# A change to a kernel

A Trainium2 kernel in Tile. Each change is traced through the code before it is run; then its result is given, and at the end why.

## The inputs

From the reference program:

~~~python
kernel_name = 'mk_cond_resid_d2_seqx_r8_4ef627'
~~~

The reference program's inputs, by name, type and shape:

~~~text
x: float32 [64, 32, 512]
itok_B_0_15: int32 [64]
itok_Bx16_0_63: int32 [64, 16]
itok_B_207_1644: int32 [64]
L0_cond_weights: float32 [16, 32, 32]
L1_cond_Wq: float32 [4096, 512]
L1_cond_Wk: float32 [1024, 512]
L1_cond_Wv: float32 [1024, 512]
L1_cond_Wo: float32 [512, 4096]
L1_cond_q_norm_w: float32 [128]
L1_cond_k_norm_w: float32 [128]
L1_cond_k_cache: float32 [64, 32, 8, 128]
L1_cond_v_cache: float32 [64, 32, 8, 128]
~~~

## The kernel

This version passes the check below.

~~~python
import math
from contextlib import ExitStack
import numpy as np
import concourse.bass as bass
import concourse.tile as tile
from concourse import mybir
from concourse.masks import make_identity
from concourse._compat import with_exitstack
F32 = mybir.dt.float32
I32 = mybir.dt.int32
AF = mybir.ActivationFunctionType
ALU = mybir.AluOpType
AX = mybir.AxisListType
PSUM = bass.MemoryType.PSUM
DRAM = bass.MemoryType.DRAM
P = 128
B, S, HID = 64, 32, 512
D, HQ, HK = 128, 32, 8
REP = HQ // HK
PAGES, PSIZE, NPP = 64, 32, 16
L = NPP * PSIZE
LK = L + S
NCOND = 16
BT = P // S
NT = B // BT
NHH = 2
GH = HK // NHH
QH = GH * REP
KC = HID // P
VC = L // P
THETA = 10000.0
EPS = 1e-6
SCALE = 1.0 / math.sqrt(D)
NEG = -1e30
PSLOT = P // PSIZE
TWO_PI = 2.0 * math.pi
C1 = 6.28125
C2 = float((np.float32(TWO_PI - C1).view(np.uint32) & np.uint32(0xFFFFF000)).view(np.float32))
C3 = TWO_PI - C1 - C2
ROUND = 12582912.0
PI_IN = 3.1415925
ZROW = PAGES * PSIZE
DIRECT = 2 * BT
PIECES = PAGES * PSIZE // P
WARM = 24
TRIG = 2
DEN_LOW, DEN_HIGH = 1e-15, 1e15
@with_exitstack
def cond_resid_paged_attention_kernel(
    ctx: ExitStack,
    tc: tile.TileContext,
    x: bass.AP,
    cond: bass.AP,
    lens: bass.AP,
    lens_row: bass.AP,
    pages: bass.AP,
    pages_v: bass.AP,
    w_cond: bass.AP,
    wq: bass.AP,
    wk: bass.AP,
    wv: bass.AP,
    wo: bass.AP,
    qn_w: bass.AP,
    kn_w: bass.AP,
    kt: bass.AP,
    vc: bass.AP,
    inv_freq: bass.AP,
    out: bass.AP,
):
    nc = tc.nc
    HD = D // 2
    const = ctx.enter_context(tc.tile_pool(name="const", bufs=1))
    dram = ctx.enter_context(tc.tile_pool(name="dram", bufs=1, space=DRAM))
    whole = ExitStack()
    whole.enter_context(tc.manual_schedule(engines={mybir.EngineType.SP}))
    opening = ExitStack()
    opening.enter_context(tc.manual_schedule())
    cond_sb = const.tile([P, NT], I32, tag="cond", name="cond_sb")
    nc.sync.dma_start(cond_sb, cond)
    lens_sb = const.tile([P, NT], I32, tag="lens", name="lens_sb")
    nc.scalar.dma_start(lens_sb, lens)
    freq = const.tile([P, HD], F32, tag="freq", name="freq")
    nc.scalar.dma_start(freq, inv_freq.partition_broadcast(P))
    norm_w = {}
    for name, src in (("q", qn_w), ("k", kn_w)):
        norm_w[name] = const.tile([P, D], F32, tag=f"norm_{name}", name=f"norm_{name}")
        nc.scalar.dma_start(norm_w[name], src.partition_broadcast(P))
    pages_sb = const.tile([B, NPP], I32, tag="pages", name="pages_sb")
    nc.scalar.dma_start(pages_sb, pages)
    lens_all_i = const.tile([P, B], I32, tag="lens_all_i", name="lens_all_i")
    nc.scalar.dma_start(lens_all_i, lens_row.partition_broadcast(P))
    part_i = const.tile([P, 1], I32, tag="part_i", name="part_i")
    nc.gpsimd.iota(part_i, pattern=[[0, 1]], base=0, channel_multiplier=1)
    ident = const.tile([P, P], F32, tag="ident", name="ident")
    make_identity(nc, ident)
    row_i = const.tile([P, 1], I32, tag="row_i", name="row_i")
    nc.vector.tensor_scalar(row_i, part_i, S - 1, None, ALU.bitwise_and)
    row = const.tile([P, 1], F32, tag="row", name="row")
    nc.vector.tensor_copy(row, row_i)
    cond_idx = const.tile([P, NT], I32, tag="cond_idx", name="cond_idx")
    nc.vector.tensor_scalar(cond_idx, cond_sb, float(S), row, ALU.mult, ALU.add)
    part = const.tile([P, 1], F32, tag="part", name="part")
    nc.vector.tensor_copy(part, part_i)
    v_idx = const.tile([P, B, VC], I32, tag="v_idx", name="v_idx")
    valid = const.tile([P, DIRECT, VC], F32, tag="valid", name="valid")
    v_row = const.tile([P, DIRECT * VC], I32, tag="v_row", name="v_row")
    pos = const.tile([P, NT], F32, tag="pos", name="pos")
    lens_all = const.tile([P, B], F32, tag="lens_all", name="lens_all")
    cos = const.tile([P, NT, HD], F32, tag="cos", name="cos")
    sin = const.tile([P, NT, HD], F32, tag="sin", name="sin")
    half_pi = const.tile([P, 1], F32, tag="half_pi", name="half_pi")
    minus_half = const.tile([P, GH], F32, tag="minus_half", name="minus_half")
    rden = const.tile([P, NHH * NT * BT, GH], F32, tag="rden", name="rden")
    key_no = {}
    def positions():
        nc.vector.memset(half_pi, math.pi / 2)
        nc.vector.memset(minus_half, -0.5)
        nc.vector.tensor_copy(pos, lens_sb)
        nc.vector.tensor_scalar(pos, pos, row, None, ALU.add)
    def angles(t0, tmp):
        t1 = t0 + TRIG
        n = TRIG * HD
        ang, turns, red = (tmp[:, i, :] for i in range(3))
        nc.vector.tensor_tensor(
            ang.rearrange("p (t f) -> p t f", f=HD),
            freq.unsqueeze(1).to_broadcast([P, TRIG, HD]),
            pos[:, t0:t1].unsqueeze(2).to_broadcast([P, TRIG, HD]),
            ALU.mult,
        )
        nc.vector.tensor_scalar(turns, ang, 1.0 / TWO_PI, ROUND, ALU.mult, ALU.add)
        nc.vector.tensor_scalar(turns, turns, ROUND, None, ALU.subtract)
        nc.vector.scalar_tensor_tensor(red, turns, -C1, ang, ALU.mult, ALU.add)
        nc.vector.scalar_tensor_tensor(red, turns, -C2, red, ALU.mult, ALU.add)
        nc.vector.scalar_tensor_tensor(red, turns, -C3, red, ALU.mult, ALU.add)
        nc.vector.tensor_scalar(red, red, PI_IN, -PI_IN, ALU.min, ALU.max)
        nc.scalar.activation(sin[:, t0:t1, :].rearrange("p t f -> p (t f)"), red, AF.Sin)
        nc.scalar.activation(turns, red, AF.Abs)
        nc.scalar.activation(
            cos[:, t0:t1, :].rearrange("p t f -> p (t f)"),
            turns,
            AF.Sin,
            bias=half_pi,
            scale=-1.0,
        )
    def keys_there(to, n):
        for c in range(VC):
            nc.vector.tensor_scalar(to[:, :, c], lens_all[:, 0:n], key_no[c], None, ALU.is_gt)
    def cached_rows(pages_at):
        row2 = const.tile([P, 1], F32, tag="row2", name="row2")
        nc.vector.tensor_scalar(row2, row, float(NHH), None, ALU.mult)
        nc.vector.tensor_scalar(
            v_row,
            pages_at[:, 0 : DIRECT * VC],
            float(PSIZE * NHH),
            row2,
            ALU.mult,
            ALU.add,
        )
        nc.vector.tensor_copy(lens_all, lens_all_i)
        for c in range(VC):
            key_no[c] = const.tile([P, 1], F32, tag=f"key{c}", name=f"key{c}")
            nc.vector.tensor_scalar_add(key_no[c], part, float(c * P))
        keys_there(valid, DIRECT)
    def table_rows(pages_at, there, at):
        keys_there(there.rearrange("p (b c) -> p b c", c=VC), B)
        past = const.tile([P, 1], F32, tag="past", name="past")
        nc.vector.tensor_scalar_add(past, row, -float(ZROW))
        nc.vector.tensor_scalar(at, pages_at, float(PSIZE), past, ALU.mult, ALU.add)
        nc.vector.tensor_tensor(at, at, there, ALU.mult)
        nc.vector.tensor_scalar_add(
            v_idx.rearrange("p b c -> p (b c)"), at, float(ZROW)
        )
    x1t_d = [
        dram.tile([P, KC * P], F32, tag=f"x1t_d{t}", name=f"x1t_d{t}") for t in range(NT)
    ]
    v_tab = [
        dram.tile([ZROW + 1, GH * (D + 1)], F32, tag=f"v_tab{hh}", name=f"v_tab{hh}")
        for hh in range(NHH)
    ]
    acc_d = [dram.tile([P, HID], F32, tag=f"acc_d{t}", name=f"acc_d{t}") for t in range(NT)]
    def run(exact):
        with ExitStack() as pools:
            steps_of(exact, pools)
    def steps_of(exact, pools):
        def pool(name, bufs, **kw):
            return pools.enter_context(
                tc.tile_pool(name=f"{name}_{int(exact)}", bufs=bufs, **kw)
            )
        wpool = pool("weights", 1)
        kv = pool("kv", 1 if exact else 2)
        act = pool("act", 2)
        work = pool("work", 2)
        small = pool("small", 4)
        if exact:
            ps_s = pool("ps_s", 1, space=PSUM)
            ps_t = pool("ps_t", 2, space=PSUM)
            ps_o = pool("ps_o", 2, space=PSUM)
            ps_p = pool("ps_p", 2, space=PSUM)
        else:
            ps_s = pool("ps_s", 2, space=PSUM)
            ps_o = pool("ps_o", 2, space=PSUM)
            ps_p = pool("ps_p", BT, space=PSUM)
        uid = f"x{int(exact)}"
        v_bufs = [
            wpool.tile([P, VC, GH, D + 1], F32, tag=f"v{i}", name=f"v{i}_{uid}")
            for i in range(2)
        ]
        vn_bufs = [
            wpool.tile([P, GH, D + 1], F32, tag=f"vn{i}", name=f"vn{i}_{uid}")
            for i in range(2)
        ]
        wt = {}
        def load_w(kind, hh, g=0):
            if kind == "q":
                src = wq[:, (hh * QH + g * REP) * D : (hh * QH + (g + 1) * REP) * D]
            elif kind == "o":
                src = wo[(hh * QH + g * REP) * D : (hh * QH + (g + 1) * REP) * D, :]
            else:
                src = (wk if kind == "k" else wv)[:, hh * GH * D : (hh + 1) * GH * D]
            t = wpool.tile(
                [P, 4, 512], F32, tag=f"w{kind}{g}", name=f"w{kind}{g}_{hh}_{uid}"
            )
            wt[kind, hh, g] = t
            if kind == "o" and not exact:
                src = src.rearrange("(h j p) e -> h p j e", h=REP, p=S)
                for h in range(REP):
                    nc.sync.dma_start(t[h * S : (h + 1) * S, :, :], src[h])
                return
            nc.sync.dma_start(t, src.rearrange("(c p) e -> p c e", p=P))
        def load_cond_weights(t):
            w_sel = work.tile([P, S], F32, tag="w_sel", name=f"w_sel_{t}_{uid}")
            nc.gpsimd.indirect_dma_start(
                out=w_sel,
                out_offset=None,
                in_=w_cond,
                in_offset=bass.IndirectOffsetOnAxis(ap=cond_idx[:, t : t + 1], axis=0),
            )
            return w_sel
        def load_x(t):
            xt = work.tile([P, HID], F32, tag="acc", name=f"xt_{t}_{uid}", bufs=3)
            nc.sync.dma_start(xt, x[t * P : (t + 1) * P, :])
            return xt, load_cond_weights(t)
        last_k = []
        def load_k(hh, b):
            k_raw = kv.tile([P, NPP, GH, PSIZE], F32, tag="k_t", name=f"k_t_{hh}_{b}_{uid}")
            with ExitStack() as order:
                if exact and last_k:
                    order.enter_context(tc.issue_after(last_k[0]))
                _, page = nc.values_load_multi_w_load_instructions(
                    pages_sb[b : b + 1, :],
                    engines=[mybir.EngineType.SP],
                    min_val=0,
                    max_val=PAGES - 1,
                    skip_runtime_bounds_check_because="a block table names pages of the cache",
                )
            for j in range(NPP):
                ins = nc.sync.dma_start(
                    k_raw[:, j, :, :].rearrange("p g r -> p (g r)"),
                    kt[hh, bass.ds(page[j], 1)].rearrange("o d e -> (o d) e"),
                )
            last_k[:] = [ins.ins]
            return k_raw
        def mask_v(b, c, raw):
            v_t, ok = v_bufs[b % 2], valid[:, b, c : c + 1]
            nc.vector.tensor_scalar(v_t[:, c, :, 0:D], raw, ok, None, ALU.mult)
            nc.vector.tensor_copy(v_t[:, c, :, D], ok.to_broadcast([P, GH]))
        def load_v(hh, b):
            v_t = v_bufs[b % 2]
            if not exact and not hh and b < DIRECT:
                if b < BT:
                    own = wpool.tile([P, VC, GH, D], F32, tag=f"wo{b}", name=f"raw_{b}")
                for c in range(VC):
                    if b < BT:
                        raw = own[:, c, :, :]
                    else:
                        raw = work.tile([P, GH, D], F32, tag="raw", name=f"raw_{b}_{c}")
                    nc.gpsimd.indirect_dma_start(
                        out=raw.rearrange("p g d -> p (g d)"),
                        out_offset=None,
                        in_=vc,
                        in_offset=bass.IndirectOffsetOnAxis(
                            ap=v_row[:, b * VC + c : b * VC + c + 1], axis=0
                        ),
                    )
                    if b:
                        mask_v(b, c, raw)
                return v_t if b else (v_t, own)
            for c in range(VC):
                nc.gpsimd.indirect_dma_start(
                    out=v_t[:, c, :, :].rearrange("p g d -> p (g d)"),
                    out_offset=None,
                    in_=v_tab[hh],
                    in_offset=bass.IndirectOffsetOnAxis(ap=v_idx[:, b, c : c + 1], axis=0),
                )
            return v_t
        staged = []
        def table_piece(hh, i):
            st = work.tile([P, GH, D + 1], F32, tag="raw", name=f"tab{hh}_{i}")
            nc.vector.memset(st[:, :, D : D + 1], 1.0)
            nc.sync.dma_start(
                st[:, :, 0:D],
                vc.rearrange("(p k h) (g d) -> h k p g d", p=P, h=NHH, g=GH)[hh, i],
            )
            staged.append((hh, i, st))
        def store_piece():
            hh, i, st = staged.pop()
            nc.sync.dma_start(
                v_tab[hh][0:ZROW, :].rearrange("(p k) e -> k p e", p=P)[i],
                st.rearrange("p g d -> p (g d)"),
            )
        def zero_row(hh):
            zeros = work.tile([1, GH * (D + 1)], F32, tag="raw", name=f"zeros{hh}")
            nc.vector.memset(zeros, 0.0)
            nc.sync.dma_start(v_tab[hh][ZROW : ZROW + 1, :], zeros)
        class Step:
            def __init__(self, n):
                self.n, self.hh, self.t = n, n // NT, n % NT
                self.name = f"{n}_{uid}"
                self.qt = {}
        def x1_a(st, mix=True):
            nonlocal x_next
            t = st.t
            if st.hh:
                st.acc = work.tile([P, HID], F32, tag="acc", name=f"acc_{st.name}", bufs=3)
                nc.sync.dma_start(st.acc, acc_d[t])
                st.x1t = work.tile([P, KC, P], F32, tag="x1t", name=f"x1t_{st.name}", bufs=1)
                nc.sync.dma_start(st.x1t.rearrange("p c q -> p (c q)"), x1t_d[t])
                return
            st.acc, w_sel = x_next
            st.bd = bd = work.tile([P, P], F32, tag="bd", name=f"bd_{st.name}")
            nc.gpsimd.memset(bd, 0.0)
            for i in range(BT):
                blk = slice(i * S, (i + 1) * S)
                nc.vector.tensor_copy(bd[blk, blk], w_sel[blk, :])
            if mix:
                x1_c(st)
            if t + 1 < NT and exact:
                x_next = load_x(t + 1)
        def x1_c(st):
            pm = ps_p.tile([P, 512], F32, tag="pp", name=f"pmix_{st.name}")
            nc.tensor.matmul(pm, st.bd, st.acc, start=True, stop=True)
            nc.vector.tensor_tensor(st.acc, pm, st.acc, ALU.add)
        def x1_b(st):
            if st.hh:
                return
            pm = ps_p.tile([P, KC, P], F32, tag="pp", name=f"px1t_{st.name}")
            for c in range(KC):
                nc.tensor.transpose(pm[:, c, :], st.acc[:, c * P : (c + 1) * P], ident)
            st.x1t = work.tile([P, KC, P], F32, tag="x1t", name=f"x1t_{st.name}", bufs=1)
            nc.scalar.copy(st.x1t, pm)
            nc.sync.dma_start(x1t_d[st.t], st.x1t.rearrange("p c q -> p (c q)"))
        def rot_tables(st):
            st.rot = {}
            c, s = cos[:, st.t, :], sin[:, st.t, :]
            for name, w in norm_w.items():
                cw = work.tile(
                    [P, 2, HD],
                    F32,
                    tag=f"cw_{name}",
                    name=f"cw_{name}_{st.name}",
                    bufs=1,
                )
                sw = work.tile(
                    [P, 2, HD],
                    F32,
                    tag=f"sw_{name}",
                    name=f"sw_{name}_{st.name}",
                    bufs=1,
                )
                w1, w2 = w[:, 0:HD], w[:, HD:D]
                nc.gpsimd.tensor_tensor(cw[:, 0, :], w1, c, ALU.mult)
                nc.gpsimd.tensor_tensor(cw[:, 1, :], w2, c, ALU.mult)
                nc.vector.scalar_tensor_tensor(
                    sw[:, 0, :], w2, -1.0, s, ALU.mult, ALU.mult
                )
                nc.gpsimd.tensor_tensor(sw[:, 1, :], w1, s, ALU.mult)
                st.rot[name] = cw, sw
        def project(st, w, name):
            pp = ps_p.tile([P, 512], F32, tag="pp", name=name)
            for c in range(KC):
                nc.tensor.matmul(
                    pp, st.x1t[:, c, :], w[:, c, :], start=(c == 0), stop=(c == KC - 1)
                )
            return pp
        def norm_rope(st, pp, name, kind):
            cw, sw = st.rot[kind]
            p4 = pp.rearrange("p (h e f) -> p h e f", h=4, e=2)
            sq = work.tile([P, 4, D], F32, tag="w2", name=f"sq_{name}", bufs=1)
            nc.scalar.activation(
                sq.rearrange("p h d -> p (h d)"), pp, AF.Square, scale=1.0 / math.sqrt(D)
            )
            ms = small.tile([P, 4], F32, tag="ms", name=f"ms_{name}")
            nc.vector.tensor_reduce(ms, sq, AX.X, ALU.add)
            nc.vector.tensor_scalar_add(ms, ms, EPS)
            rs = small.tile([P, 4], F32, tag="rs", name=f"rs_{name}")
            nc.gpsimd.tensor_tensor(rs, ms, minus_half, ALU.pow)
            r = work.tile([P, 4, 2, HD], F32, tag="w1", name=f"rope_{name}")
            u = work.tile([P, 4, 2, HD], F32, tag="w2", name=f"ropeu_{name}", bufs=1)
            nc.vector.tensor_tensor(
                r.rearrange("p h e f -> p h (e f)"),
                pp.rearrange("p (h d) -> p h d", h=4),
                cw.rearrange("p e f -> p (e f)").unsqueeze(1).to_broadcast([P, 4, D]),
                ALU.mult,
            )
            for e in range(2):
                nc.vector.tensor_tensor(
                    u[:, :, e, :],
                    p4[:, :, 1 - e, :],
                    sw[:, e, :].unsqueeze(1).to_broadcast([P, 4, HD]),
                    ALU.mult,
                )
            nc.vector.tensor_tensor(r, r, u, ALU.add)
            rd = r.rearrange("p h e f -> p h (e f)")
            nc.vector.tensor_tensor(
                rd, rd, rs.unsqueeze(2).to_broadcast([P, 4, D]), ALU.mult
            )
            return rd
        def transposed(rd, name):
            pt = ps_p.tile([P, 4, P], F32, tag="pp", name=f"pt_{name}")
            for h in range(4):
                nc.tensor.transpose(pt[:, h, :], rd[:, h, :], ident)
            return pt
        def k_a(st):
            if st.n or exact:
                rot_tables(st)
            name = f"k_{st.name}"
            pp = project(st, wt["k", st.hh, 0], f"pp_{name}")
            st.k_rope = norm_rope(st, pp, name, "k")
        def k_b(st):
            pt = transposed(st.k_rope, f"k_{st.name}")
            st.kn = act.tile([P, GH, P], F32, tag="kn", name=f"kn_{st.name}")
            nc.scalar.copy(st.kn, pt)
        def v_a(st):
            pp = project(st, wt["v", st.hh, 0], f"pp_v_{st.name}")
            st.vn = vn_bufs[st.n % 2]
            nc.scalar.copy(st.vn[:, :, 0:D], pp.rearrange("p (g d) -> p g d", g=GH))
        def q_a(st, g):
            name = f"q_{st.name}_{g}"
            pp = project(st, wt["q", st.hh, g], f"pp_{name}")
            st.qt[g] = norm_rope(st, pp, name, "q")
        def q_b(st, g):
            pt = transposed(st.qt[g], f"q_{st.name}_{g}")
            qt = act.tile([P, BT, REP, S], F32, tag=f"qt{g}", name=f"qt_{st.name}_{g}")
            nc.scalar.copy(
                qt.rearrange("p b h s -> p h b s"),
                pt.rearrange("p h (b s) -> p h b s", b=BT),
            )
            st.qt[g] = qt
        def out_proj(st):
            po = ps_p.tile([P, HID], F32, tag="pp", name=f"pout_{st.name}")
            for i in range(QH):
                nc.tensor.matmul(
                    po,
                    st.ot[:, i, :],
                    wt["o", st.hh, i // 4][:, i % 4, :],
                    start=(i == 0),
                    stop=(i == QH - 1),
                )
            nc.vector.tensor_tensor(st.acc, po, st.acc, ALU.add)
            if exact or st is steps[-1]:
                store(st)
        def store(st):
            nc.sync.dma_start(
                out[st.t * P : (st.t + 1) * P, :] if st.hh else acc_d[st.t], st.acc
            )
        def new_ot(st):
            st.ot = act.tile([P, QH, P], F32, tag="ot", name=f"ot_{st.name}", bufs=1)
        class Batch:
            def __init__(self, st, bt):
                self.st, self.bt = st, bt
                self.n = st.n * BT + bt
                self.name = f"{st.name}_{bt}"
                self.b = st.t * BT + bt
                self.k_raw = load_k(st.hh, self.b)
                self.k, self.pr = {}, {}
            def load_values(self):
                self.v_t = load_v(self.st.hh, self.b)
        last = {}
        def queries(ba, g):
            return ba.st.qt[g][:, ba.bt].rearrange("p h s -> p (h s)")
        def head_keys(ba, g):
            k = work.tile([P, NPP, PSIZE], F32, tag="kh", name=f"kh_{ba.name}_{g}", bufs=4)
            last["dve"] = nc.vector.tensor_copy(k, ba.k_raw[:, :, g, :]).ins
            ba.k[g] = k.rearrange("p j r -> p (j r)")
        def scores(ba, g):
            ps = ps_s.tile([P, VC, P], F32, tag="ps", name=f"ps_{ba.name}_{g}")
            for c in range(VC):
                nc.tensor.matmul(
                    ps[:, c, :],
                    ba.k[g][:, c * P : (c + 1) * P],
                    queries(ba, g),
                    start=True,
                    stop=True,
                )
            pr = work.tile([P, VC, P], F32, tag="pr", name=f"pr_{ba.name}_{g}", bufs=3)
            last["act"] = nc.scalar.activation(pr, ps, AF.Exp, scale=SCALE).ins
            ba.pr[g] = pr
        def new_scores(st):
            ps = ps_p.tile([P, GH, P], F32, tag="pp", name=f"psn_{st.name}")
            for g in range(GH):
                for bt in range(BT):
                    own = slice(bt * S, (bt + 1) * S)
                    nc.tensor.matmul(
                        ps[own, g, :],
                        st.kn[:, g, own],
                        st.qt[g][:, bt].rearrange("p h s -> p (h s)"),
                        start=True,
                        stop=True,
                    )
            st.pn = work.tile([P, GH, P], F32, tag="pn", name=f"pn_{st.name}", bufs=1)
            nc.scalar.activation(st.pn, ps, AF.Exp, scale=SCALE)
        def new_values(st, g0):
            if g0 == 0:
                st.nv = work.tile(
                    [P, BT, GH, D + 1], F32, tag="nv", name=f"nv_{st.name}", bufs=1
                )
            pv = [
                ps_p.tile([P, 2, D + 1], F32, tag="pp", name=f"pnv_{st.name}_{g0}_{bt}")
                for bt in range(BT)
            ]
            for i in range(2):
                for bt in range(BT):
                    own = slice(bt * S, (bt + 1) * S)
                    nc.tensor.matmul(
                        pv[bt][:, i, :],
                        st.pn[own, g0 + i, :],
                        st.vn[own, g0 + i, :],
                        start=True,
                        stop=True,
                    )
            for bt in range(BT):
                nc.scalar.copy(st.nv[:, bt, g0 : g0 + 2, :], pv[bt])
        def values(ba, g):
            if g % 2 == 0:
                ba.po = ps_o.tile([P, 2, D + 1], F32, tag="po", name=f"po_{ba.name}_{g}")
            for c in range(VC):
                nc.tensor.matmul(
                    ba.po[:, g % 2, :],
                    ba.pr[g][:, c, :],
                    ba.v_t[:, c, g, :],
                    start=(c == 0),
                    stop=(c == VC - 1),
                )
            if g == 0:
                ba.o = work.tile([P, GH, D], F32, tag="o", name=f"o_{ba.name}", bufs=1)
            if g % 2:
                both = slice(g - 1, g + 1)
                t = ba.st.nv[:, ba.bt, both, :]
                nc.vector.tensor_tensor(t, ba.po, t, ALU.add)
                rd = rden[:, ba.n, both]
                nc.vector.reciprocal(rd, t[:, :, D])
                nc.vector.tensor_tensor(
                    ba.o[:, both, :],
                    t[:, :, 0:D],
                    rd.unsqueeze(2).to_broadcast([P, 2, D]),
                    ALU.mult,
                )
        def turn(ba):
            nc.vector.transpose(
                ba.st.ot[:, :, ba.bt * S : (ba.bt + 1) * S],
                ba.o.rearrange("p g (j d) -> p (g j) d", d=S),
            )
        def exact_batch(ba, key_no):
            st, bt = ba.st, ba.bt
            ba.load_values()
            vn_b = kv.tile([S, GH, D + 1], F32, tag="vn_b", name=f"vn_b_{ba.name}")
            nc.gpsimd.dma_start(vn_b, st.vn[bt * S : (bt + 1) * S, :, :])
            mask = kv.tile([P, LK], F32, tag="mask", name=f"mask_{ba.name}")
            nc.vector.tensor_scalar(
                mask, key_no, lens_all[:, ba.b : ba.b + 1], NEG, ALU.is_ge, ALU.mult
            )
            for g in range(GH):
                name = f"{ba.name}_{g}"
                q = queries(ba, g)
                ps = ps_s.tile([P, LK], F32, tag="ps", name=f"ps_{name}")
                nc.tensor.matmul(
                    ps[:, 0:L], q, ba.k_raw[:, :, g, :], start=True, stop=True
                )
                nc.tensor.matmul(
                    ps[:, L:LK],
                    q,
                    st.kn[:, g, bt * S : (bt + 1) * S],
                    start=True,
                    stop=True,
                )
                p = work.tile([P, LK], F32, tag="sm", name=f"sm_{name}")
                nm = small.tile([P, 1], F32, tag="nm", name=f"nm_{name}")
                nc.vector.tensor_tensor_reduce(
                    p, ps, mask, -SCALE, 3.0e38, ALU.add, ALU.min, nm
                )
                den = small.tile([P, 1], F32, tag="den", name=f"den_{name}")
                nc.scalar.activation(p, p, AF.Exp, bias=nm, scale=-1.0, accum_out=den)
                rd = small.tile([P, 1], F32, tag="rd", name=f"rd_{name}")
                nc.vector.reciprocal(rd, den)
                nc.vector.tensor_scalar(p, p, rd, None, ALU.mult)
                pt = ps_t.tile([P, VC, P], F32, tag="pt", name=f"ppt_{name}")
                for c in range(VC):
                    nc.tensor.transpose(pt[:, c, :], p[:, c * P : (c + 1) * P], ident)
                po = ps_o.tile([P, 2, P], F32, tag="po", name=f"po_{name}")
                nc.tensor.transpose(po[0:S, 1, :], p[:, L:LK], ident)
                pts = work.tile([P, VC + 1, P], F32, tag="pts", name=f"pts_{name}")
                nc.scalar.copy(pts[:, 0:VC, :], pt)
                nc.scalar.copy(pts[0:S, VC, :], po[0:S, 1, :])
                o = po[:, 0, :]
                for c in range(VC):
                    nc.tensor.matmul(
                        o, ba.v_t[:, c, g, 0:D], pts[:, c, :], start=(c == 0), stop=False
                    )
                nc.tensor.matmul(
                    o, vn_b[:, g, 0:D], pts[0:S, VC, :], start=False, stop=True
                )
                nc.vector.tensor_copy(
                    st.ot[:, g * REP : (g + 1) * REP, bt * S : (bt + 1) * S],
                    o.rearrange("p (h s) -> p h s", h=REP),
                )
        steps = [Step(n) for n in range(NHH * NT)]
        x_next = load_x(0)
        if exact:
            nc.gpsimd.memset(vn_bufs[0], 0.0)
            nc.gpsimd.memset(vn_bufs[1], 0.0)
            key_no = wpool.tile([P, LK], F32, tag="key_no", name="key_no")
            key_no_i = work.tile([P, LK], I32, tag="sm", name="key_no_i")
            nc.gpsimd.iota(key_no_i, pattern=[[1, LK]], base=0, channel_multiplier=0)
            nc.vector.tensor_copy(key_no, key_no_i)
            nc.vector.memset(key_no[:, L:LK], -1e9)
            for st in steps:
                if st.t == 0:
                    load_w("k", st.hh)
                    load_w("v", st.hh)
                    for g in range(GH):
                        load_w("q", st.hh, g)
                        load_w("o", st.hh, g)
                x1_a(st)
                x1_b(st)
                k_a(st)
                k_b(st)
                v_a(st)
                for g in range(GH):
                    q_a(st, g)
                    q_b(st, g)
                new_ot(st)
                for bt in range(BT):
                    exact_batch(Batch(st, bt), key_no)
                out_proj(st)
            return
        first, second = steps[0:2]
        load_w("q", 0, 0)
        load_w("k", 0)
        load_w("v", 0)
        load_w("q", 0, 1)
        batch = Batch(first, 0)
        load_w("q", 0, 2)
        x_second = load_x(1)
        load_w("q", 0, 3)
        later = Batch(first, 1)
        warm = ps_p.tile([P, P], F32, tag="pp", name="warm")
        for _ in range(WARM):
            nc.tensor.matmul(warm, ident, ident, start=True, stop=True)
        pages_at = work.tile([P, B * VC], I32, tag="pr", name="pages_at", bufs=3)
        nc.scalar.dma_start(pages_at, pages_v)
        positions()
        trig = work.tile([P, 3, TRIG * HD], F32, tag="trig", name="trig0", bufs=1)
        angles(0, trig)
        x1_a(first, mix=False)
        x1_c(first)
        x1_b(first)
        rot_tables(first)
        cached_rows(pages_at)
        nc.vector.memset(vn_bufs[0][:, :, D : D + 1], 1.0)
        nc.vector.memset(vn_bufs[1][:, :, D : D + 1], 1.0)
        trig = work.tile([P, 3, TRIG * HD], F32, tag="trig", name="trig1", bufs=1)
        angles(TRIG, trig)
        rows_at = work.tile([P, 2, B * VC], F32, tag="pr", name="rows_at", bufs=3)
        table_rows(pages_at, rows_at[:, 0, :], rows_at[:, 1, :])
        q_a(first, 0)
        k_a(first)
        batch.v_t, raw = load_v(0, 0)
        head_keys(batch, 0)
        head_keys(batch, 1)
        v_a(first)
        head_keys(batch, 2)
        head_keys(batch, 3)
        q_a(first, 1)
        q_b(first, 0)
        k_b(first)
        x_next = x_second
        x1_a(second, mix=False)
        for c in range(VC):
            mask_v(0, c, raw[:, c, :, :])
        q_a(first, 2)
        scores(batch, 0)
        q_a(first, 3)
        q_b(first, 1)
        scores(batch, 1)
        values(batch, 0)
        x1_c(second)
        q_b(first, 2)
        scores(batch, 2)
        x1_b(second)
        head_keys(later, 0)
        head_keys(later, 1)
        v_a(second)
        q_b(first, 3)
        scores(batch, 3)
        new_scores(first)
        later.load_values()
        new_values(first, 0)
        values(batch, 1)
        new_values(first, 2)
        head_keys(later, 2)
        head_keys(later, 3)
        values(batch, 2)
        opening.close()
        def pieces(st):
            do = {
                0: (x1_a,),
                2: (x1_b,),
                4: (k_a, (q_a, 0)),
                5: ((q_a, 1),),
                6: (v_a, k_b, (q_b, 0)),
                8: ((q_a, 2), (q_b, 1)),
                10: ((q_a, 3), (q_b, 2)),
                13: ((q_b, 3),),
            }
            if st is second:
                do[6] = (k_b, (q_b, 0))
            return do
        valued, turned = (batch, GH - 1), batch
        new_ot(first)
        batch, later = later, Batch(first, 2)
        x_next = load_x(2)
        i_table = 0
        for st in steps:
            if st.n:
                new_ot(st)
            ahead = steps[st.n + 1] if st.n + 1 < len(steps) else None
            fill = pieces(ahead) if ahead else {}
            for bt in range(0 if st.n else 1, BT):
                this = batch
                for g in range(GH):
                    slot = bt * GH + g
                    scores(this, g)
                    if slot == 0:
                        new_scores(st)
                    if slot in (1, 2):
                        new_values(st, 2 * (slot - 1))
                    for piece in fill.get(slot, ()):
                        if isinstance(piece, tuple):
                            piece[0](ahead, piece[1])
                        else:
                            piece(ahead)
                    if slot == 3:
                        out_proj(steps[st.n - 1])
                        if st.n + 1 < NT // TRIG:
                            tmp = work.tile(
                                [P, 3, TRIG * HD], F32, tag="trig", name=f"trig_{st.n}", bufs=1
                            )
                            with tc.issue_after(last["dve"]), tc.issue_after(last["act"]):
                                angles((st.n + 1) * TRIG, tmp)
                    if slot == 5 and st.n:
                        store(steps[st.n - 1])
                    if slot == 6 and 0 < st.n and st.n + 2 < NT:
                        x_next = load_x(st.n + 2)
                    for i in range(len(staged)):
                        store_piece()
                    if st.n < 2 and i_table < PIECES and g != 2:
                        table_piece(0, i_table)
                        i_table += 1
                    if 4 <= st.n < 12 and slot in (5, 9):
                        table_piece(1, 2 * (st.n - 4) + slot // 8)
                    if st.n in (1, 12) and slot == 11:
                        zero_row(st.n // 12)
                    if st.n in (0, NT) and slot in (12, 13, 14, 15):
                        load_w("o", st.hh, slot - 12)
                    if st.t == NT - 2 and st.hh + 1 < NHH:
                        if slot == 11:
                            load_w("k", st.hh + 1)
                            load_w("v", st.hh + 1)
                        if slot in (12, 13):
                            for i in range(2):
                                load_w("q", st.hh + 1, 2 * (slot - 12) + i)
                    if valued is not None:
                        values(*valued)
                    valued = this, g
                    if g == 1 and turned is not None:
                        turn(turned)
                    if later is not None:
                        head_keys(later, g)
                        if g == 2:
                            later.load_values()
                turned = this
                batch, later = later, None
                n = st.n * BT + bt + 2
                if n < NHH * NT * BT:
                    later = Batch(steps[n // BT], n % BT)
        values(*valued)
        turn(turned)
        out_proj(steps[-1])
        rd = rden.rearrange("p n g -> p (n g)")
        good = work.tile([P, NHH * NT * BT * GH], F32, tag="w1", name="good")
        nc.vector.tensor_scalar(good, rd, DEN_LOW, None, ALU.is_ge)
        nc.vector.scalar_tensor_tensor(good, rd, DEN_HIGH, good, ALU.is_le, ALU.mult)
        count = small.tile([P, 1], F32, tag="ms", name="count")
        nc.vector.tensor_reduce(count, good, AX.X, ALU.add)
        ones = small.tile([P, 1], F32, tag="rs", name="ones")
        nc.vector.memset(ones, 1.0)
        pc = ps_p.tile([1, 1], F32, tag="pp", name="pcount")
        nc.tensor.matmul(pc, count, ones, start=True, stop=True)
        nc.vector.tensor_scalar(
            redo, pc, float(P * NHH * NT * BT * GH), None, ALU.not_equal
        )
    redo = const.tile([1, 1], I32, tag="redo", name="redo")
    run(False)
    whole.close()
    again = nc.values_load(redo[0:1, 0:1])
    with tc.If(again > 0):
        run(True)
def _laid_out(i):
    c = np.ascontiguousarray
    by_token = lambda a: c(np.repeat(a, S).reshape(NT, P).T)
    bt = i["itok_Bx16_0_63"]
    return {
        "x": c(i["x"]).reshape(B * S, HID),
        "cond": by_token(i["itok_B_0_15"]),
        "lens": by_token(i["itok_B_207_1644"]),
        "lens_row": c(i["itok_B_207_1644"]).reshape(1, B),
        "pages": c(bt),
        "pages_v": c(np.repeat(bt.reshape(B * VC, PSLOT), PSIZE, axis=1).T),
        "w_cond": c(i["L0_cond_weights"]).reshape(NCOND * S, S),
        "wq": c(i["L1_cond_Wq"].T),
        "wk": c(i["L1_cond_Wk"].T),
        "wv": c(i["L1_cond_Wv"].T),
        "wo": c(i["L1_cond_Wo"].T),
        "qn_w": c(i["L1_cond_q_norm_w"]).reshape(1, D),
        "kn_w": c(i["L1_cond_k_norm_w"]).reshape(1, D),
        "kt": c(
            i["L1_cond_k_cache"]
            .reshape(PAGES, PSIZE, NHH, GH, D)
            .transpose(2, 0, 4, 3, 1)
        ).reshape(NHH, PAGES, D, GH * PSIZE),
        "vc": c(i["L1_cond_v_cache"]).reshape(PAGES * PSIZE * NHH, GH * D),
        "inv_freq": (THETA ** (-np.arange(0, D, 2) / D)).astype(np.float32).reshape(1, D // 2),
    }
def kernel(**inputs):
    import concourse.bacc as _bacc
    from concourse.bass_utils import run_bass_kernel_spmd as _run
    nc = _bacc.Bacc("TRN2", target_bir_lowering=False, num_devices=1)
    arrays, args = {}, []
    for name, a in _laid_out({k: np.asarray(v) for k, v in inputs.items()}).items():
        arrays[f"in_{name}_dram"] = a
        args.append(
            nc.dram_tensor(
                f"in_{name}_dram", a.shape, mybir.dt.from_np(a.dtype), kind="ExternalInput"
            ).ap()
        )
    args.append(nc.dram_tensor("out_0_dram", (B * S, HID), F32, kind="ExternalOutput").ap())
    with tile.TileContext(nc) as tc:
        cond_resid_paged_attention_kernel(tc, *args)
    r = _run(nc, [arrays], core_ids=[0])
    return r.results[0]["out_0_dram"].reshape(B, S, HID)
~~~

## The check

Each version is built for the chip and then run in the instruction-level simulator with its race detector on. The run must end, and the outputs must be finite and agree with the reference within bounds. A version can fail by a data race, a semaphore race, a deadlock, NaN or inf, wrong values, a read of memory that it has not written, or a refusal by the build. The simulator fills memory that was never written with NaN and refuses most reads of bytes that still belong to an earlier tile. Tile gives a tile its slot at its first write; tiles of one tag take their slots in the order in which the code first writes them, while other ready work may be reordered; a deadlock over slots is found when the kernel is built. The race detector takes semaphore waits and drains, with what follows from them, as order. Queue order serves between TensorE's matmuls and transposes, except in the row-tile case below; on another engine it does not order a compute instruction's write after an earlier compute instruction's read, whatever the distance. It also counts as data races, when nothing orders them, two engines on one PSUM bank and 32-partition quadrant, reads included; two matmuls from different row tiles of one tiling mode into one bank and quadrant; and two Pool instructions in which different Q7 cores both read or both write the same 16 partitions, the cores being counted from each operand's start partition. A wait on an engine's compute instruction covers its earlier compute instructions. Most reads of SBUF or PSUM bytes last written under another tensor's name are refused, padding included.

## Change 1, to the kernel above

~~~diff
--- before.py
+++ after.py
@@ -40,8 +40,8 @@
 ROUND = 12582912.0
 PI_IN = 3.1415925
 ZROW = PAGES * PSIZE
-DIRECT = 2 * BT
-PIECES = PAGES * PSIZE // P
+DIRECT = BT + 2
+PARTS = 4
 WARM = 24
 TRIG = 2
 DEN_LOW, DEN_HIGH = 1e-15, 1e15
@@ -110,6 +110,7 @@
     sin = const.tile([P, NT, HD], F32, tag="sin", name="sin")
     half_pi = const.tile([P, 1], F32, tag="half_pi", name="half_pi")
     minus_half = const.tile([P, GH], F32, tag="minus_half", name="minus_half")
+    table_one = const.tile([P, ZROW // P * GH], F32, tag="table_one", name="table_one")
     rden = const.tile([P, NHH * NT * BT, GH], F32, tag="rden", name="rden")
     key_no = {}
     def positions():
@@ -209,6 +210,7 @@
             wpool.tile([P, GH, D + 1], F32, tag=f"vn{i}", name=f"vn{i}_{uid}")
             for i in range(2)
         ]
+        last = {}
         wt = {}
         def load_w(kind, hh, g=0):
             if kind == "q":
@@ -260,9 +262,12 @@
                 )
             last_k[:] = [ins.ins]
             return k_raw
-        def mask_v(b, c, raw):
+        def mask_v(b, c, raw, eng=None):
             v_t, ok = v_bufs[b % 2], valid[:, b, c : c + 1]
-            nc.vector.tensor_scalar(v_t[:, c, :, 0:D], raw, ok, None, ALU.mult)
+            if eng is nc.scalar:
+                nc.scalar.activation(v_t[:, c, :, 0:D], raw, AF.Copy, scale=ok)
+            else:
+                nc.vector.tensor_scalar(v_t[:, c, :, 0:D], raw, ok, None, ALU.mult)
             nc.vector.tensor_copy(v_t[:, c, :, D], ok.to_broadcast([P, GH]))
         def load_v(hh, b):
             v_t = v_bufs[b % 2]
@@ -282,9 +287,9 @@
                             ap=v_row[:, b * VC + c : b * VC + c + 1], axis=0
                         ),
                     )
-                    if b:
+                    if b >= BT:
                         mask_v(b, c, raw)
-                return v_t if b else (v_t, own)
+                return v_t if b >= BT else (v_t, own)
             for c in range(VC):
                 nc.gpsimd.indirect_dma_start(
                     out=v_t[:, c, :, :].rearrange("p g d -> p (g d)"),
@@ -293,20 +298,18 @@
                     in_offset=bass.IndirectOffsetOnAxis(ap=v_idx[:, b, c : c + 1], axis=0),
                 )
             return v_t
-        staged = []
-        def table_piece(hh, i):
-            st = work.tile([P, GH, D + 1], F32, tag="raw", name=f"tab{hh}_{i}")
-            nc.vector.memset(st[:, :, D : D + 1], 1.0)
+        def table_ones(hh):
             nc.sync.dma_start(
-                st[:, :, 0:D],
-                vc.rearrange("(p k h) (g d) -> h k p g d", p=P, h=NHH, g=GH)[hh, i],
-            )
-            staged.append((hh, i, st))
-        def store_piece():
-            hh, i, st = staged.pop()
+                v_tab[hh][0:ZROW, :].rearrange("(p k) (g e) -> p k g e", p=P, g=GH)[
+                    :, :, :, D : D + 1
+                ],
+                table_one.rearrange("p (k g e) -> p k g e", g=GH, e=1),
+            )
+        def table_part(hh, i):
+            rows = slice(i * ZROW // PARTS, (i + 1) * ZROW // PARTS)
             nc.sync.dma_start(
-                v_tab[hh][0:ZROW, :].rearrange("(p k) e -> k p e", p=P)[i],
-                st.rearrange("p g d -> p (g d)"),
+                v_tab[hh][rows, :].rearrange("n (g e) -> n g e", g=GH)[:, :, 0:D],
+                vc.rearrange("(n h) (g d) -> h n g d", h=NHH, g=GH)[hh, rows],
             )
         def zero_row(hh):
             zeros = work.tile([1, GH * (D + 1)], F32, tag="raw", name=f"zeros{hh}")
@@ -393,7 +396,7 @@
             nc.vector.tensor_reduce(ms, sq, AX.X, ALU.add)
             nc.vector.tensor_scalar_add(ms, ms, EPS)
             rs = small.tile([P, 4], F32, tag="rs", name=f"rs_{name}")
-            nc.gpsimd.tensor_tensor(rs, ms, minus_half, ALU.pow)
+            last["pool"] = nc.gpsimd.tensor_tensor(rs, ms, minus_half, ALU.pow).ins
             r = work.tile([P, 4, 2, HD], F32, tag="w1", name=f"rope_{name}")
             u = work.tile([P, 4, 2, HD], F32, tag="w2", name=f"ropeu_{name}", bufs=1)
             nc.vector.tensor_tensor(
@@ -421,7 +424,7 @@
                 nc.tensor.transpose(pt[:, h, :], rd[:, h, :], ident)
             return pt
         def k_a(st):
-            if st.n or exact:
+            if st.n > 1 or exact:
                 rot_tables(st)
             name = f"k_{st.name}"
             pp = project(st, wt["k", st.hh, 0], f"pp_{name}")
@@ -475,12 +478,18 @@
                 self.k, self.pr = {}, {}
             def load_values(self):
                 self.v_t = load_v(self.st.hh, self.b)
-        last = {}
+                if isinstance(self.v_t, tuple):
+                    self.v_t, raw = self.v_t
+                    for c in range(VC):
+                        mask_v(self.b, c, raw[:, c, :, :])
         def queries(ba, g):
             return ba.st.qt[g][:, ba.bt].rearrange("p h s -> p (h s)")
-        def head_keys(ba, g):
+        def head_keys(ba, g, eng=None):
             k = work.tile([P, NPP, PSIZE], F32, tag="kh", name=f"kh_{ba.name}_{g}", bufs=4)
-            last["dve"] = nc.vector.tensor_copy(k, ba.k_raw[:, :, g, :]).ins
+            if eng is nc.scalar:
+                nc.scalar.copy(k, ba.k_raw[:, :, g, :])
+            else:
+                last["dve"] = nc.vector.tensor_copy(k, ba.k_raw[:, :, g, :]).ins
             ba.k[g] = k.rearrange("p j r -> p (j r)")
         def scores(ba, g):
             ps = ps_s.tile([P, VC, P], F32, tag="ps", name=f"ps_{ba.name}_{g}")
@@ -646,16 +655,20 @@
         first, second = steps[0:2]
         load_w("q", 0, 0)
         load_w("k", 0)
-        load_w("v", 0)
         load_w("q", 0, 1)
         batch = Batch(first, 0)
         load_w("q", 0, 2)
+        load_w("v", 0)
+        load_w("q", 0, 3)
         x_second = load_x(1)
-        load_w("q", 0, 3)
         later = Batch(first, 1)
-        warm = ps_p.tile([P, P], F32, tag="pp", name="warm")
-        for _ in range(WARM):
-            nc.tensor.matmul(warm, ident, ident, start=True, stop=True)
+        nc.gpsimd.memset(table_one, 1.0)
+        table_ones(0)
+        def keep_warm(n):
+            warm = ps_p.tile([P, P], F32, tag="pp", name="warm")
+            for _ in range(n):
+                nc.tensor.matmul(warm, ident, ident, start=True, stop=True)
+        keep_warm(WARM)
         pages_at = work.tile([P, B * VC], I32, tag="pr", name="pages_at", bufs=3)
         nc.scalar.dma_start(pages_at, pages_v)
         positions()
@@ -663,47 +676,48 @@
         angles(0, trig)
         x1_a(first, mix=False)
         x1_c(first)
+        keep_warm(6)
         x1_b(first)
+        keep_warm(4)
         rot_tables(first)
         cached_rows(pages_at)
         nc.vector.memset(vn_bufs[0][:, :, D : D + 1], 1.0)
         nc.vector.memset(vn_bufs[1][:, :, D : D + 1], 1.0)
         trig = work.tile([P, 3, TRIG * HD], F32, tag="trig", name="trig1", bufs=1)
         angles(TRIG, trig)
-        rows_at = work.tile([P, 2, B * VC], F32, tag="pr", name="rows_at", bufs=3)
-        table_rows(pages_at, rows_at[:, 0, :], rows_at[:, 1, :])
+        batch.v_t, raw = load_v(0, 0)
         q_a(first, 0)
         k_a(first)
-        batch.v_t, raw = load_v(0, 0)
-        head_keys(batch, 0)
-        head_keys(batch, 1)
-        v_a(first)
-        head_keys(batch, 2)
-        head_keys(batch, 3)
+        for g in range(GH):
+            head_keys(batch, g, nc.scalar)
         q_a(first, 1)
         q_b(first, 0)
+        scores(batch, 0)
+        for c in range(VC):
+            mask_v(0, c, raw[:, c, :, :], nc.scalar)
+        q_a(first, 2)
         k_b(first)
         x_next = x_second
         x1_a(second, mix=False)
-        for c in range(VC):
-            mask_v(0, c, raw[:, c, :, :])
-        q_a(first, 2)
-        scores(batch, 0)
-        q_a(first, 3)
+        v_a(first)
         q_b(first, 1)
         scores(batch, 1)
         values(batch, 0)
-        x1_c(second)
+        q_a(first, 3)
+        rot_tables(second)
         q_b(first, 2)
         scores(batch, 2)
+        head_keys(later, 0, nc.scalar)
+        head_keys(later, 1, nc.scalar)
+        x1_c(second)
         x1_b(second)
-        head_keys(later, 0)
-        head_keys(later, 1)
+        rows_at = work.tile([P, 2, B * VC], F32, tag="w1", name="rows_at")
+        table_rows(pages_at, rows_at[:, 0, :], rows_at[:, 1, :])
+        later.load_values()
         v_a(second)
         q_b(first, 3)
         scores(batch, 3)
         new_scores(first)
-        later.load_values()
         new_values(first, 0)
         values(batch, 1)
         new_values(first, 2)
@@ -714,7 +728,7 @@
         def pieces(st):
             do = {
                 0: (x1_a,),
-                2: (x1_b,),
+                3: (x1_b,),
                 4: (k_a, (q_a, 0)),
                 5: ((q_a, 1),),
                 6: (v_a, k_b, (q_b, 0)),
@@ -729,7 +743,6 @@
         new_ot(first)
         batch, later = later, Batch(first, 2)
         x_next = load_x(2)
-        i_table = 0
         for st in steps:
             if st.n:
                 new_ot(st)
@@ -761,15 +774,14 @@
                         store(steps[st.n - 1])
                     if slot == 6 and 0 < st.n and st.n + 2 < NT:
                         x_next = load_x(st.n + 2)
-                    for i in range(len(staged)):
-                        store_piece()
-                    if st.n < 2 and i_table < PIECES and g != 2:
-                        table_piece(0, i_table)
-                        i_table += 1
-                    if 4 <= st.n < 12 and slot in (5, 9):
-                        table_piece(1, 2 * (st.n - 4) + slot // 8)
-                    if st.n in (1, 12) and slot == 11:
-                        zero_row(st.n // 12)
+                    if st.n == 0 and slot in (4, 5, 6, 7):
+                        table_part(0, slot - 4)
+                    if st.n == 5 and slot == 5:
+                        table_ones(1)
+                    if 6 <= st.n < 10 and slot == 5:
+                        table_part(1, st.n - 6)
+                    if st.n in (0, 10) and slot == 8:
+                        zero_row(st.n // 10)
                     if st.n in (0, NT) and slot in (12, 13, 14, 15):
                         load_w("o", st.hh, slot - 12)
                     if st.t == NT - 2 and st.hh + 1 < NHH:
@@ -787,7 +799,8 @@
                     if later is not None:
                         head_keys(later, g)
                         if g == 2:
-                            later.load_values()
+                            with tc.issue_after(last["pool"]):
+                                later.load_values()
                 turned = this
                 batch, later = later, None
                 n = st.n * BT + bt + 2
~~~

### Trace

1. The diff, in order.
- Constants: `DIRECT` goes 8 to 6, `PIECES` goes, `PARTS = 4` arrives.
- `table_one` [128, 64] F32 is added in const (256 B a partition).
- `last = {}` moves to the top of `steps_of`.
- `mask_v` and `head_keys` gain a ScalarE form.
- `load_v` returns `(v_t, own)` for b < 4 and masks at once only for b = 4, 5; `load_values` masks the others.
- `table_piece`/`store_piece` become `table_ones` (SBUF to DRAM) and `table_part` (DRAM to DRAM).
- `last["pool"]` records the pow.
- `k_a` calls `rot_tables` only for n > 1 or in the exact run.
- Opening: load order, three `warm` tiles of tag `pp`, `rows_at` from tag `pr` to `w1`, `rot_tables(second)`, and moved pieces.
- Loop: `x1_b` at slot 3, table writes at new slots, zero rows at steps 0 and 10, `issue_after(last["pool"])`.

2. `DIRECT = 6`. `v_row` has 24 columns and is filled from `pages_at[:, 0 : DIRECT * VC]`, 24 columns. `valid` is [P, 6, 4], filled by `keys_there(valid, DIRECT)`. The direct branch runs for b = 0..5, so its last index is 5*4+3 = 23. In bounds. No surviving line uses `PIECES`, `staged` or `i_table`.

3. Table contents. `table_ones` writes column D of each of 4 groups: rows `(p k)` with p=128, k=16, so 8192 words, from `table_one` [128, 16*4]; both views are [128,16,4,1]. `table_part` i writes rows 512i to 512i+511, columns 0:D, from `vc` row 2n+hh, group g; both are [512,4,128]. With i = 0, 1, 3 the starts are 0, 512, 1536, and the end is 2048 = ZROW. `zero_row` writes row 2048 whole. Every byte of [2049, 516] gets written, and no two writers touch the same element. The old map `(p k h)` gave the same row n.

4. Is a table read before its writers in code order? Step 0 starts at bt=1, so slots 4..7 issue the four parts and slot 8 the zero row. Batch 6 is the first to use the table; its load comes while batch 5 is `this`, step 1 slot 6. For hh=1: ones at step 5, parts at 6..9, zero row at 10; batch 64 loads during batch 63, step 15. All writers precede, and `v_tab` is a tracked DRAM tile, so the gather waits on them. The exact run reads the same finished tables.

5. One-word DMA runs: the last dim is size 1, and the outer dims collapse to step 129. The Trainium skill calls such a transfer slow, one descriptor per element, and limits an HWDGE DMA to 65,535 per engine. With 128 outermost, k=16 and each engine gets 512 plus the completion. Legal by count. `table_one` is written by the Pool memset before both uses and never rewritten.

6. ScalarE operands. `activation(..., AF.Copy, scale=ok)` takes a [P,1] SBUF scale and the default bias; the skill allows a per-partition scale pointer. The result is raw times 0 or 1, as on VectorE. The ones column is still copied by VectorE to other bytes. `nc.scalar.copy` of `k_raw` reads and writes SBUF. Both legal.

7. `mask_v` for b=1..3: `load_values` unpacks the tuple and masks four chunks, so `v_t` is fully written. For b=2 the masks rewrite `v_bufs[0]` at slot 6, after `values(batch,3)` of batch 0 issued at slot 4; Tile adds that wait. Tags `wo0..wo3`: own 3 is loaded at slot 10 and `load_w("o", 0, 3)` comes at slot 15; own 2 at slot 6 against slot 14. Own first each time.

8. Tag `pr`, three slots: `pages_at`, pr0, pr1 hold all three. pr2 is first written in `scores(batch, 2)` while `pages_at` is still wanted by `table_rows` later. Can this lock up? `values(batch, 0)` precedes it and is the last reader of pr0, so that slot returns to the free pool. pr3 comes after `table_rows` and takes the slot of `pages_at`. No cycle.

9. Tag `w1`, two slots of 2048 B; `rows_at` is 2*256*4 = 2048 B. Sequence: q0, k, q1, q2, q3, rows_at. q1 needs q0's transposes: PE runs q1's projection, then `q_b(first,0)`, waiting on nothing from q1's `r`. q2 needs `k_b`, which follows only q2's projection. q3 needs `q_b1`, rows_at needs `q_b2`; both come earlier. `table_rows` frees it before second's ropes. Closed.

10. Tag `kh`, four slots: batch 0 takes all; later 0 and 1 come after scores 0 and 1, later 2 and 3 after scores 2 and 3. Closed by those matmuls.

11. Single-buffered tiles. `rot_tables(second)` overwrites cw/sw after `q_a(first, 3)`, the last reader for first, and `k_a(first)` is earlier. Its cos/sin for t=1 come from `angles(0, trig)`, since TRIG=2 covers t=0,1. `x1_b(second)` replaces `x1t` after `v_a(first)` and `q_a(first, 3)`. `k_a(second)` at slot 4 then uses the tables already set on `st.rot`; the first two steps are excluded exactly by `st.n > 1`.

12. Tag `pp`, four one-bank slots: each `warm` has no reader and frees when its matmuls end. pmix2 is drained by a VectorE add that precedes `table_rows`; px1t2 by a ScalarE copy whose only predecessors are exp 2 and two key copies. PE waits on nothing behind itself. The reused name `warm` is never read; how the builder treats a repeated name is not printed.

13. Opening queues. VectorE's masks for batch 1 wait on the Pool gather, which sits behind `rot_tables(second)` on Pool; that waits on q3's VectorE work, already earlier. For its data, SP's `table_ones(0)` waits only on a Pool memset behind the w_sel gathers. No ring.

14. `issue_after(last["pool"])`: at slot 10 the recorded pow is the one of `q_a(ahead, 3)` traced in that same slot. It needs projection, squares and a sum, none of which needs the next batch's values. The edge points forward. In step 0 the opening's pow already exists.

15. Moving `x1_b` to slot 3 still precedes `k_a` at slot 4; for second, slots 0 and 3 never run because step 0 starts at slot 4. `last` is defined before `norm_rope` in both runs. `zeros` (2064 B) keeps the `raw` tag size, and its first write precedes raw_4 at slot 14.

16. Weighing: no certain fault was found. The riskiest new access is the slot for pr2 with `pages_at` still live, closed by `values(batch, 0)`; next come the word-sized table DMA and the repeated `warm` name. The forecast is a pass.

Verdict before the run: it passes the check (chance of passing: 77 in 100).

### Result

The version passed the check. It also gave the right result on a Trainium2 chip.

## Why change 1 passed

A near version deadlocked:

~~~text
DeadlockException: Deadlock detected!
Tile w_sel_3_x0_1725 (needed by I-1728, InstDMACopy from kernel.py::234) is waiting for a slot of tag 'w_sel' of pool 'work_0' (bufs=2); all of that tag's slots are held by w_sel_1_x0_237, w_sel_2_x0_796.
Tile cw_q_1_x0_464 (needed by I-466, InstTensorTensor from kernel.py::374) is waiting for a slot of tag 'cw_q' of pool 'work_0' (bufs=1); all of that tag's slots are held by cw_q_0_x0_364.
Tile sw_q_1_x0_465 (needed by I-468, InstTensorScalarPtr from kernel.py::376) is waiting for a slot of tag 'sw_q' of pool 'work_0' (bufs=1); all of that tag's slots are held by sw_q_0_x0_365.
[cut]
~~~

From that version to this one:

~~~diff
--- before.py
+++ after.py
@@ -663,4 +663,5 @@
         x_second = load_x(1)
         later = Batch(first, 1)
+        nc.gpsimd.memset(table_one, 1.0)
         table_ones(0)
         def keep_warm(n):
@@ -668,5 +669,4 @@
             for _ in range(n):
                 nc.tensor.matmul(warm, ident, ident, start=True, stop=True)
-        nc.gpsimd.memset(table_one, 1.0)
         keep_warm(WARM)
         pages_at = work.tile([P, B * VC], I32, tag="pr", name="pages_at", bufs=3)
@@ -691,5 +691,4 @@
         for g in range(GH):
             head_keys(batch, g, nc.scalar)
-        rot_tables(second)
         q_a(first, 1)
         q_b(first, 0)
@@ -706,4 +705,5 @@
         values(batch, 0)
         q_a(first, 3)
+        rot_tables(second)
         q_b(first, 2)
         scores(batch, 2)
~~~

The weakest place is `rot_tables(second)`. Its `cw_q`, `sw_q`, `cw_k` and `sw_k` tiles each have `bufs=1`. First's q tables are read by every `norm_rope` of `q_a(first, 0)` to `q_a(first, 3)`, and first's k tables by `k_a(first)`. Here the call stands after `q_a(first, 3)`, so every reader that must free a slot precedes the writes that need it.

The near version called it before `q_a(first, 1)`. `cw_q_1` then waited on `cw_q_0`, and `sw_q_1` on `sw_q_0`, just as the message lists, while three later `q_a` calls still had to read the old tiles. Those calls need VectorE, where the first `sw` write stands, and Pool for the `pow`, where the `cw` writes stand. The opening runs under `tc.manual_schedule()`, so the readers likely stayed behind the blocked writes. The `w_sel_3` line is likely a consequence: `w_sel_1` is read only by `x1_a(second)`, further on. The diff also moves the `memset` of `table_one`, which in the near version stands after the `table_ones(0)` that reads it; no printed line of the message names that tile.

The deciding rule comes from the message and the code: a tag's slot is taken at first write and, with `bufs=1`, must first be freed by the old tile's last reader. Tile found the cycle while building, so the near version gave no program for a chip. The passing version also ran correctly on one.

The trace in hindsight. The forecast was right. Step 11 decided it, naming `q_a(first, 3)` as "the last reader for first", and step 13 followed Pool behind `rot_tables(second)`. Step 16 ranked the `pr` slot as riskiest and did not mention this one. Step 12 is false in "only predecessors are exp 2 and two key copies": ScalarE also has, earlier in code order, the Square of `q_a(first, 3)` and the copy of `q_b(first, 2)`, among others; none closes a cycle. Step 1 is inexact in "`load_values` masks the others": batch 0 is loaded by `load_v(0, 0)` and masked in the opening itself, so `load_values` masks only b=1..3, as step 7 says. The remaining numbers recount correctly. The pass settles the repeated `warm` name and the word-sized table DMA, and the chip run gave right values too. Step 12 left the repeated name open because the builder's handling is not printed.

To carry over. When a call that rewrites `bufs=1` tiles is moved earlier in a manually scheduled stretch, list every reader of the old tiles and check that each stands before the first new write.
